# Re-ordered hand-over from attention to the gated FFN: first-tile PSUM banks, ternary-weight clip placement, and the matching PE, ACT and DVE order and waits

A Trainium2 kernel in raw Bass, reviewed for correctness before it was run.

## The reference

~~~python
import numpy as np
import jax
import jax.numpy as jnp
def _softmax(x, axis=-1):
    return jax.nn.softmax(x, axis=axis)
def _gelu(x):
    return jax.nn.gelu(x, approximate=True)
def _silu(x):
    return jax.nn.silu(x)
def _sigmoid(x):
    return jax.nn.sigmoid(x)
def _layernorm(x, axis=-1, eps=1e-05):
    m = jnp.mean(x, axis=axis, keepdims=True)
    v = jnp.var(x, axis=axis, keepdims=True)
    return (x - m) / jnp.sqrt(v + eps)
def _scatter_add(tgt, idx, src, axis=0):
    return tgt.at[idx].add(src)
def _segment_sum(src, seg, n):
    return jax.ops.segment_sum(src, seg, n)
kernel_name = 'mk_flamingo_gated_d1_seqx_r4_1e1a6c'
def setup_inputs(seed: int=0):
    np.random.seed(seed)
    _w = jnp.asarray
    def _rec_inputs():
        import jax
        import jax.numpy as jnp
        _rk = jax.random.key(seed)
        x = -0.000125 + 0.9999 * jax.random.normal(jax.random.fold_in(_rk, 1), (8, 256, 512), jnp.float32)
        _lenS = 256 - jax.random.randint(jax.random.fold_in(_rk, 7), (8,), 0, max(1, 256 // 4) + 1, jnp.int32)
        _lenS2 = 256 - jax.random.randint(jax.random.fold_in(_rk, 8), (8,), 0, max(1, 256 // 4) + 1, jnp.int32)
        _ctx_2048P = jax.random.normal(jax.random.fold_in(_rk, 11), (8, 16, 512), jnp.float32)
        _ctx_2048c = jax.random.dirichlet(jax.random.fold_in(_rk, 511), 0.3 * jnp.ones((16,), jnp.float32), (8, 256))
        _ctx_2048t = jnp.einsum('bsk,bkd->bsd', _ctx_2048c, _ctx_2048P)
        _ctx_2048t = _ctx_2048t * jax.lax.rsqrt(jnp.mean(jnp.square(_ctx_2048t)) + 1e-12) * 0.953939
        ctx_2048 = -1.52775e-05 + 0.999936 * (_ctx_2048t + 0.3 * jax.random.normal(jax.random.fold_in(_rk, 611), (8, 256, 512), jnp.float32))
        _g = jax.random.normal(jax.random.fold_in(_rk, 9001), (2, 1), jnp.float32)
        _g = jnp.sign(_g) * jnp.maximum(jnp.abs(_g), 1.0) + (_g == 0) * 1.0
        g_xattn = _g[0]
        g_ffn = _g[1]
        return (x, ctx_2048, g_xattn, g_ffn)
    x, ctx_2048, g_xattn, g_ffn = _rec_inputs()
    def _L0_xattn_setup():
        import jax, jax.numpy as jnp
        import numpy as np
        B, DIM1, DIM2, LATENT, T = (16, 256, 256, 128, 512)
        LN_EPS = 1e-05
        key = jax.random.key(seed)
        ks = jax.random.split(key, 8)
        def xavier(k, shape):
            fan_out, fan_in = shape
            std = float(np.sqrt(2.0 / (fan_in + fan_out)))
            return jax.random.normal(k, shape, dtype=jnp.float32) * std
        return {'input1': jax.random.normal(ks[0], (B, DIM1, T), dtype=jnp.float32), 'input2': jax.random.normal(ks[1], (B, DIM2, T), dtype=jnp.float32), 'theta_w': xavier(ks[2], (LATENT, DIM2)), 'theta_b': jnp.zeros((LATENT,), jnp.float32), 'phi_w': xavier(ks[3], (LATENT, DIM1)), 'phi_b': jnp.zeros((LATENT,), jnp.float32), 'g_w': xavier(ks[4], (LATENT, DIM1)), 'g_b': jnp.zeros((LATENT,), jnp.float32), 'ln_gamma': jnp.ones((LATENT, T), jnp.float32), 'ln_beta': jnp.zeros((LATENT, T), jnp.float32), 'out_w': xavier(ks[5], (DIM2, LATENT)), 'out_b': jnp.zeros((DIM2,), jnp.float32)}
    _L0_xattn_all = _L0_xattn_setup()
    _L0_xattn_in = {k: v for k, v in _L0_xattn_all.items() if k in ('theta_w', 'theta_b', 'phi_w', 'phi_b', 'g_w', 'g_b', 'ln_gamma', 'ln_beta', 'out_w', 'out_b')}
    del _L0_xattn_all
    def _L0_ffn_setup():
        import jax, jax.numpy as jnp
        import numpy as np
        N_EMBD = 512
        D_FF = 4 * N_EMBD
        BATCH, SEQ = (4, 512)
        EPS = 1e-05
        def rmsnorm(x):
            return x * jax.lax.rsqrt(jnp.mean(x * x, axis=-1, keepdims=True) + 1e-06)
        def activation_quant(x):
            scale = 127.0 / jnp.clip(jnp.max(jnp.abs(x), axis=-1, keepdims=True), EPS, None)
            return jnp.clip(jnp.round(x * scale), -128, 127) / scale
        def weight_quant(w):
            scale = 1.0 / jnp.clip(jnp.mean(jnp.abs(w)), EPS, None)
            return jnp.clip(jnp.round(w * scale), -1, 1) / scale
        def bitlinear(x, w):
            xn = rmsnorm(x)
            xq = xn + jax.lax.stop_gradient(activation_quant(xn) - xn)
            wq = w + jax.lax.stop_gradient(weight_quant(w) - w)
            return jnp.einsum('bsi,oi->bso', xq, wq)
        key = jax.random.key(seed)
        k0, k1, k2, k3 = jax.random.split(key, 4)
        x = jax.random.normal(k0, (BATCH, SEQ, N_EMBD), dtype=jnp.float32)
        s_in = 1.0 / np.sqrt(N_EMBD)
        s_ff = 1.0 / np.sqrt(D_FF)
        w1 = jax.random.normal(k1, (D_FF, N_EMBD), dtype=jnp.float32) * s_in
        w2 = jax.random.normal(k2, (D_FF, N_EMBD), dtype=jnp.float32) * s_in
        w3 = jax.random.normal(k3, (N_EMBD, D_FF), dtype=jnp.float32) * s_ff
        return {'x': x, 'w1': w1, 'w2': w2, 'w3': w3}
    _L0_ffn_all = _L0_ffn_setup()
    _L0_ffn_in = {k: v for k, v in _L0_ffn_all.items() if k in ('w1', 'w2', 'w3')}
    del _L0_ffn_all
    return {'x': x, 'ctx_2048': ctx_2048, 'g_xattn': g_xattn, 'g_ffn': g_ffn, 'L0_xattn_theta_w': _L0_xattn_in['theta_w'], 'L0_xattn_theta_b': _L0_xattn_in['theta_b'], 'L0_xattn_phi_w': _L0_xattn_in['phi_w'], 'L0_xattn_phi_b': _L0_xattn_in['phi_b'], 'L0_xattn_g_w': _L0_xattn_in['g_w'], 'L0_xattn_g_b': _L0_xattn_in['g_b'], 'L0_xattn_ln_gamma': _L0_xattn_in['ln_gamma'], 'L0_xattn_ln_beta': _L0_xattn_in['ln_beta'], 'L0_xattn_out_w': _L0_xattn_in['out_w'], 'L0_xattn_out_b': _L0_xattn_in['out_b'], 'L0_ffn_w1': _L0_ffn_in['w1'], 'L0_ffn_w2': _L0_ffn_in['w2'], 'L0_ffn_w3': _L0_ffn_in['w3']}
def reference(x, ctx_2048, g_xattn, g_ffn, L0_xattn_theta_w, L0_xattn_theta_b, L0_xattn_phi_w, L0_xattn_phi_b, L0_xattn_g_w, L0_xattn_g_b, L0_xattn_ln_gamma, L0_xattn_ln_beta, L0_xattn_out_w, L0_xattn_out_b, L0_ffn_w1, L0_ffn_w2, L0_ffn_w3):
    import jax
    import jax.numpy as jnp
    def _L0_xattn_ref(input1, input2, theta_w, theta_b, phi_w, phi_b, g_w, g_b, ln_gamma, ln_beta, out_w, out_b):
        import jax, jax.numpy as jnp
        import numpy as np
        B, DIM1, DIM2, LATENT, T = (16, 256, 256, 128, 512)
        LN_EPS = 1e-05
        theta_x = jnp.einsum('ld,bdt->btl', theta_w, input2) + theta_b
        phi_x = jnp.einsum('ld,bdt->blt', phi_w, input1) + phi_b[:, None]
        scores = jnp.einsum('btl,bls->bts', theta_x, phi_x)
        p = jax.nn.softmax(scores, axis=-1)
        g_x = jnp.einsum('ld,bdt->btl', g_w, input1) + g_b
        t_x = jnp.einsum('bts,bsl->blt', p, g_x)
        mu = jnp.mean(t_x, axis=(1, 2), keepdims=True)
        var = jnp.var(t_x, axis=(1, 2), keepdims=True)
        h = (t_x - mu) * jax.lax.rsqrt(var + LN_EPS) * ln_gamma + ln_beta
        h = jax.nn.relu(h)
        w_t = jnp.einsum('ol,blt->bot', out_w, h) + out_b[None, :, None]
        return w_t + input2
    def _L0_ffn_ref(x, w1, w2, w3):
        import jax, jax.numpy as jnp
        import numpy as np
        N_EMBD = 512
        D_FF = 4 * N_EMBD
        BATCH, SEQ = (4, 512)
        EPS = 1e-05
        def rmsnorm(x):
            return x * jax.lax.rsqrt(jnp.mean(x * x, axis=-1, keepdims=True) + 1e-06)
        def activation_quant(x):
            scale = 127.0 / jnp.clip(jnp.max(jnp.abs(x), axis=-1, keepdims=True), EPS, None)
            return jnp.clip(jnp.round(x * scale), -128, 127) / scale
        def weight_quant(w):
            scale = 1.0 / jnp.clip(jnp.mean(jnp.abs(w)), EPS, None)
            return jnp.clip(jnp.round(w * scale), -1, 1) / scale
        def bitlinear(x, w):
            xn = rmsnorm(x)
            xq = xn + jax.lax.stop_gradient(activation_quant(xn) - xn)
            wq = w + jax.lax.stop_gradient(weight_quant(w) - w)
            return jnp.einsum('bsi,oi->bso', xq, wq)
        h = jax.nn.silu(bitlinear(x, w1)) * bitlinear(x, w2)
        return bitlinear(h, w3)
    x = x + jnp.tanh(g_xattn[0]) * _L0_xattn_ref(_layernorm(x, axis=-1), ctx_2048, L0_xattn_theta_w, L0_xattn_theta_b, L0_xattn_phi_w, L0_xattn_phi_b, L0_xattn_g_w, L0_xattn_g_b, L0_xattn_ln_gamma, L0_xattn_ln_beta, L0_xattn_out_w, L0_xattn_out_b)
    x = x + jnp.tanh(g_ffn[0]) * _L0_ffn_ref(_layernorm(x, axis=-1), L0_ffn_w1, L0_ffn_w2, L0_ffn_w3)
    return x
_drawn_inputs = setup_inputs
def setup_inputs(seed=0):
    import zlib
    import numpy as np
    out = dict(_drawn_inputs(seed))
    spreads = {'L0_xattn_theta_b': (0.0, 0.1),
     'L0_xattn_phi_b': (0.0, 0.1),
     'L0_xattn_g_b': (0.0, 0.1),
     'L0_xattn_ln_gamma': (1.0, 0.2),
     'L0_xattn_ln_beta': (0.0, 0.1),
     'L0_xattn_out_b': (0.0, 0.1)}
    factors = {}
    for name, (base, spread) in spreads.items():
        noise = np.random.default_rng([zlib.crc32(name.encode()), seed]).standard_normal(out[name].shape)
        drawn = base * np.exp(spread * noise) if base else spread * noise
        out[name] = jnp.asarray(drawn.astype(out[name].dtype))
    for name, factor in factors.items():
        out[name] = (out[name] * factor).astype(out[name].dtype)
    return out
~~~

## The kernel before

This version passed the check below.

Parts that the change does not touch are left out, as marked.

~~~python
from contextlib import ExitStack
import concourse.bass as bass
from concourse import mybir
F32 = mybir.dt.float32
BF16 = mybir.dt.bfloat16
F32R = mybir.dt.float32r
ALU = mybir.AluOpType
ACT = mybir.ActivationFunctionType
AX_X = mybir.AxisListType.X
P = 128
ROUND = 1.5 * 2.0 ** 23
LN_EPS = 1e-5
RMS_EPS = 1e-6
QUANT_EPS = 1e-5
QMAX = 127.0
def wait_apart(eng, sem, value, passed):
    eng.wait_ge(sem, value)
    eng.sem_inc(passed, 1)
class Tally:
    def __init__(self, sem):
        self.sem, self.n, self.moved = sem, 0, 0
    def inc(self, ins):
# ... lines 23 to 34 left out
def gated_cross_attention_bitffn(nc, x, ctx_in, gates_in, biases_in, theta_wt, phi_wt, g_wt, gamma, beta, out_wt, w1t, w2t, w3t,
                                 out):
    B, D, T = x.shape
    L = theta_wt.shape[1]
    FF = w1t.shape[1]
    DH = D // P
    TC = T // P
    NT = B * DH
    KI = T // P
    KF = FF // P
    FC = FF // 512
    WCOLS = KI * FF
    WCH = WCOLS // 4
    WAB = WCOLS // 8
# ... lines 49 to 54 left out
    with ExitStack() as ctx:
        def sb(name, shape, dt=F32):
            return ctx.enter_context(nc.sbuf_tensor(name, shape, dt))
        def ps(name, shape, dt=F32):
            return ctx.enter_context(nc.psum_tensor(name, shape, dt))
        def sem(name):
            return ctx.enter_context(nc.semaphore(name))
# ... lines 62 to 69 left out
        gs = sb("gs", [P, 2, T])
        prob = sb("prob", [P, TC, T])
        probT = sb("probT", [P, TC, T])
        hn = sb("hn", [P, T])
        theta_w = sb("theta_w", [P, DH, L])
# ... lines 75 to 91 left out
        xrs = sb("xrs", [P, DH])
        nmax = sb("nmax", [P, TC])
        esum = sb("esum", [P, TC])
        rsum = sb("rsum", [P, TC])
        tst = sb("tst", [P, 6])
        tmv = sb("tmv", [P, 2])
# ... lines 98 to 107 left out
        s12 = sb("s12", [P, 2, 2])
        m4 = sb("m4", [P, FC])
        ssq = sb("ssq", [P, FC])
        hsc = sb("hsc", [P, 8])
        dq = sb("dq", [P, 2])
        S1 = WCOLS
        h_sb = [stage[:, k * FF:(k + 1) * FF] for k in range(2)]
        hT_sb = stage[:, 2 * FF:2 * FF + FF // 2].bitcast(BF16)
        hq = stage[:, 3 * FF:3 * FF + FF // 2].bitcast(BF16)
        y_sb = stage[:, S1:S1 + 2 * T].rearrange("p (k t) -> p k t", k=2)
        xq = stage[:, S1 + 2 * T:S1 + 3 * T].bitcast(BF16)
        xT = stage[:, S1 + 3 * T:S1 + 4 * T].bitcast(BF16)
        sil = stage[:, S1 + 4 * T:S1 + 6 * T].rearrange("p (k t) -> p k t", k=2)
        xo = stage[:, S1 + 6 * T:S1 + 8 * T].rearrange("p (k t) -> p k t", k=2)
        junk = stage[:, S1 + 8 * T:S1 + 9 * T]
        banks = [ps(f"bank{n}", [P, 512]) for n in range(8)]
        b_th, b_ph, b_gt = banks[0], banks[1], banks[2]
        b_sc = [banks[0], banks[1], banks[3], banks[4]]
        b_pt = banks[5:7]
        b_at = [banks[3], banks[4]]
        b_st = banks[7]
        b_u1 = [banks[0], banks[2]]
        b_u2 = [banks[1], banks[3]]
        b_first = [(banks[0], banks[1]), (banks[0], banks[1]), (banks[5], banks[6]), (banks[0], banks[1])]
        b_hT = [banks[4], banks[5]]
        b_dn = banks[6]
        b_xT = banks[7]
        (consts_loaded, ident_made, gates_ready, xvar_ready, xrstd_ready, xn_ready, xc_made, proj_done, th_ready,
         ph_ready, g_ready, sc_done, smax_ready, exp_done, rsum_ready, pnorm_ready, pT_done, pT_ready,
         tx_done, lmean_ready, mu_done, dev_ready, var_done, txvar_ready, txrstd_ready, gam_done,
         hn_ready, z_ready, out_done, x2_ready, wabs_done, wpart_ready, wtot_done, winv_ready, wround_done,
         wq_done) = [sem(n) for n in (
            "consts_loaded", "ident_made", "gates_ready", "xvar_ready", "xrstd_ready", "xn_ready", "xc_made",
            "proj_done", "th_ready", "ph_ready", "g_ready", "sc_done", "smax_ready", "exp_done", "rsum_ready",
            "pnorm_ready", "pT_done", "pT_ready", "tx_done", "lmean_ready", "mu_done", "dev_ready",
            "var_done", "txvar_ready", "txrstd_ready", "gam_done", "hn_ready", "z_ready", "out_done",
            "x2_ready", "wabs_done", "wpart_ready", "wtot_done", "winv_ready", "wround_done", "wq_done")]
        x_loaded = [sem(f"x_loaded{s}") for s in range(2)]
        c_loaded = [sem(f"c_loaded{s}") for s in range(2)]
        w_loaded = [sem(f"w_loaded{c}") for c in range(4)]
        small_loaded, proj_w_loaded = sem("small_loaded"), sem("proj_w_loaded")
        (fvar_ready, y_ready, frstd_ready, fms_ready, fr_ready, fqs_ready, xq_ready, xt_done, xT_ready, up1_done, up2_done,
         sil_done, hm_done, sq_done, hms_ready, hr_ready, qs_ready, hq_ready, hT_done, hTa_ready,
         hTb_ready, dn_done, xo_ready) = [sem(n) for n in (
            "fvar_ready", "y_ready", "frstd_ready", "fms_ready", "fr_ready", "fqs_ready", "xq_ready", "xt_done", "xT_ready",
            "up1_done", "up2_done", "sil_done", "hm_done", "sq_done", "hms_ready", "hr_ready", "qs_ready",
            "hq_ready", "hT_done", "hTa_ready", "hTb_ready", "dn_done", "xo_ready")]
        xo_free = [sem(f"xo_free{k}") for k in range(2)]
# ... lines 156 to 161 left out
        NSMALL, NPROJ, NCONST = 2, 3, 3
# ... lines 163 to 208 left out
        def _(pool):
# ... lines 210 to 219 left out
            def inv_root(dst, src, ready, n, done):
                pool.wait_ge(ready, n)
                nc.gpsimd.tensor_tensor(dst, src, neghalf[:, 0:src.shape[1]], ALU.pow).then_inc(done, 1)
            def residual(b, s, turn):
                pool.wait_ge(x_loaded[s], 16 * turn)
                pool.wait_ge(c_loaded[s], 16 * turn)
                for o in range(DH):
                    at = x2[:, (2 * b + o) * T:(2 * b + o + 1) * T]
# ... lines 228 to 244 left out
            def normalise(i, chunks):
                if chunks[0] == 0:
                    wait_apart(pool, rsum_ready, i + 1, waits_passed)
                for c in chunks:
                    nc.gpsimd.tensor_scalar(prob[:, c], prob[:, c], rsum[:, c:c + 1], 1.0, ALU.mult, ALU.mult)\
                        .then_inc(pnorm_ready, 1)
            def step(i, s, turn, before=True, weight=None):
                inv_root(xrs[:, :], xve[:, :], xvar_ready, i + 2, xrstd_ready)
                if weight is not None and s == 1:
# ... lines 254 to 291 left out
            def hidden_quant(t, k, last=False):
# ... lines 293 to 300 left out
                for half in halves:
                    wait_apart(pool, pool_chain, link.value() - (len(halves) - 1 - half), waits_passed)
                    nc.gpsimd.tensor_scalar(hq[:, half * FF // 2:(half + 1) * FF // 2],
                                            h_sb[k][:, half * FF // 2:(half + 1) * FF // 2], -ROUND, 1.0,
# ... lines 305 to 336 left out
        def _(act):
# ... lines 338 to 362 left out
            def relu(i):
                act.wait_ge(hn_ready, i + 1)
                nc.scalar.activation(hn[:, :], hn[:, :], ACT.Relu).then_inc(z_ready, 1)
            def evac_p(i, chunks):
                for c in chunks:
                    act.wait_ge(pT_done, 4 * i + c + 1)
                    nc.scalar.copy(probT[:, c], b_pt[c % 2][:, :]).then_inc(pT_ready, 1)
            def i_is_last(i):
                return isinstance(i, int) and i == B - 1
            def step(i, s, before=True, older=True, weight=None):
                half = 4 * (1 - s)
                def piece(n):
# ... lines 375 to 386 left out
                if i_is_last(i):
                    center(0, 0)
                    center(0, 1)
                if before:
                    evac_p(i - 1, (0, 1))
                piece(2)
                if before:
                    evac_p(i - 1, (2, 3))
                if i_is_last(i):
                    evac_x(0, banks[5])
                piece(3)
                for c in range(TC):
                    if c == 0 and not (isinstance(i, int) and i == 0):
                        act.wait_ge(rsum_ready, i)
                    act.wait_ge(smax_ready, 4 * i + c + 1)
                    nc.scalar.activation(prob[:, c], b_sc[c][:, :], ACT.Exp, bias=nmax[:, c:c + 1],
                                         accum_out=esum[:, c:c + 1]).then_inc(exp_done, 1)
            step(0, 0, before=False, older=False)
            step(1, 1, older=False, weight=0)
            with act.Fori(1, B // 2 - 1) as j:
                step(2 * j, 0, weight=j - 1)
                step(2 * j + 1, 1, weight=j)
            step(B - 2, 0, weight=B // 2 - 2)
            step(B - 1, 1)
            def silu(t, k, c, u):
                if c == 0 and k == 0:
                    act.wait_ge(s12_ready, 2 * u + 2)
                act.wait_ge(up1_done, 4 * t + c + 1)
                bank = b_first[c][0] if isinstance(t, int) and t == 0 else b_u1[c % 2]
                nc.scalar.activation(sil[:, c % 2], bank[:, :], ACT.Silu, scale=s12[:, 0, k:k + 1])\
                    .then_inc(sil_done, 1)
            def square(t, k, c):
                act.wait_ge(hm_done, 4 * t + c + 1)
                if c == 0 and not (isinstance(t, int) and t == 0):
                    act.wait_ge(hms_ready, t)
                if c > 0:
# ... lines 423 to 425 left out
            def evac_h(t):
                for half, ready in enumerate((hTa_ready, hTb_ready)):
                    act.wait_ge(hT_done, 2 * t + 1 + half)
                    nc.scalar.copy(hT_sb[:, half * FF // 2:(half + 1) * FF // 2], b_hT[half][:, :].bitcast(BF16))\
                        .then_inc(ready, 1)
            def tile(t, k, u, before=True, prep=True):
                silu(t, k, 0, u)
                silu(t, k, 1, u)
                square(t, k, 0)
                silu(t, k, 2, u)
                square(t, k, 1)
                if before:
                    evac_h(t - 1)
                silu(t, k, 3, u)
                square(t, k, 2)
                square(t, k, 3)
                if k == 0 and prep:
                    center(u + 1, 0)
                    center(u + 1, 1)
                if k == 1 and prep:
                    evac_x(u + 1)
            silu(0, 0, 0, 0)
            relu(B - 2)
            square(0, 0, 0)
            evac_p(B - 1, range(TC))
            silu(0, 0, 1, 0)
            square(0, 0, 1)
            silu(0, 0, 2, 0)
            square(0, 0, 2)
            silu(0, 0, 3, 0)
            relu(B - 1)
            square(0, 0, 3)
            center(1, 0)
            center(1, 1)
            tile(1, 1, 0)
            with act.Fori(1, NT // 2 - 1) as u:
                tile(2 * u, 0, u)
                tile(2 * u + 1, 1, u)
            tile(NT - 2, 0, NT // 2 - 1, prep=False)
            tile(NT - 1, 1, NT // 2 - 1, prep=False)
            evac_h(NT - 1)
        @block.vector
        def _(dve):
            link = Tally(dve_chain)
            V = nc.vector
            def x_stats(b, s, turn):
                dve.wait_ge(x_loaded[s], 16 * turn)
                for o in range(DH):
                    link.inc(V.bn_stats(xst[:, o], x_sb[:, s, o]))
            def x_mean(b):
# ... lines 476 to 478 left out
                link.wait(dve)
                if not (isinstance(b, int) and b == 0):
                    dve.wait_ge(xn_ready, 2 * b)
                V.tensor_scalar(xnm[:, :], xmv[:, :, 0], -1.0, None, ALU.mult).then_inc(xnm_ready, 1)
                V.tensor_scalar(xve[:, :], xmv[:, :, 1], LN_EPS, None, ALU.add).then_inc(xvar_ready, 1)
            def row_max(i, c):
                dve.wait_ge(sc_done, 4 * i + c + 1)
                V.tensor_reduce(nmax[:, c:c + 1], b_sc[c][:, :], AX_X, ALU.max, negate=True)\
                    .then_inc(smax_ready, 1)
            def weight_scale(k):
# ... lines 489 to 492 left out
                V.reciprocal(winv[:, :], wmt[:, :]).then_inc(winv_ready, 1)
            def weight_clip(k, c):
                dve.wait_ge(wround_done, 4 * k + c + 1)
                dst = wq[:, bass.ds(k * WCOLS + c * WCH, WCH)]
# ... lines 497 to 507 left out
            def weight_part(k):
                dve.wait_ge(wabs_done, 8 * k + 8)
                V.tensor_reduce(wpart[:, :], wsum[:, :], AX_X, ALU.add).then_inc(wpart_ready, 1)
            def tx_var(i):
                dve.wait_ge(var_done, i + 1)
                V.tensor_scalar(tsc[:, 4:5], b_st[:, 1:2], LN_EPS, None, ALU.add).then_inc(txvar_ready, 1)
            def tx_norm(i):
                dve.wait_ge(txrstd_ready, i + 1)
                dve.wait_ge(gam_done, i + 1)
                V.scalar_tensor_tensor(hn[:, :], hn[:, :], tsc[:, 5:6], bet[:, :], ALU.mult, ALU.add)\
                    .then_inc(hn_ready, 1)
            def add_out(i):
                for o in range(DH):
                    dve.wait_ge(out_done, 2 * i + o + 1)
                    dve.wait_ge(xc_made, 2 * i + o + 1)
                    at = x2[:, bass.ds((2 * i + o) * T, T)]
                    V.scalar_tensor_tensor(at, b_at[o][:, :], tg[:, 0:1], at, ALU.mult, ALU.add).then_inc(x2_ready, 1)
            def tx_mean(i):
                dve.wait_ge(tx_done, i + 1)
                link.inc(V.bn_stats(tst[:, :], b_gt[:, :]))
# ... lines 528 to 530 left out
                V.tensor_tensor(tsc[:, 0:1], tmv[:, 0:1], biases[:, 2:3], ALU.add).then_inc(lmean_ready, 1)
            def tx_dev(i):
                dve.wait_ge(mu_done, i + 1)
                link.inc(V.tensor_tensor(tsc[:, 1:2], biases[:, 2:3], b_st[:, 0:1], ALU.subtract))
                link.wait(dve)
                link.inc(V.tensor_tensor(tsc[:, 2:3], tmv[:, 0:1], tsc[:, 1:2], ALU.add))
                link.wait(dve)
                V.scalar_tensor_tensor(tsc[:, 3:4], tsc[:, 2:3], tsc[:, 2:3], tmv[:, 1:2], ALU.mult, ALU.add)\
                    .then_inc(dev_ready, 1)
            def tx_gamma(i):
                if not (isinstance(i, int) and i == 0):
                    dve.wait_ge(out_done, 2 * i)
                V.scalar_tensor_tensor(hn[:, :], b_gt[:, :], tsc[:, 1:2], gam[:, :], ALU.add, ALU.mult)\
                    .then_inc(gam_done, 1)
            def sum_inverse(i):
                dve.wait_ge(exp_done, 4 * i + 4)
                V.reciprocal(rsum[:, :], esum[:, :]).then_inc(rsum_ready, 1)
            def step(i, s, turn, before=True, older=True, weight=None):
                if weight is not None and s == 1:
                    weight_part(weight)
                x_stats(i + 1, 1 - s, turn + s)
                if older:
                    tx_norm(i - 2)
                x_mean(i + 1)
                low_parts(i)
                if weight is not None and s == 1:
                    weight_scale(weight)
                if older:
                    add_out(i - 2)
                if weight is not None:
                    for c in ((2, 3), (0, 1))[s]:
                        weight_clip(weight, c)
                if before:
                    tx_mean(i - 1)
                row_max(i, 0)
                if before:
                    tx_dev(i - 1)
                row_max(i, 1)
                row_max(i, 2)
                row_max(i, 3)
                if before:
                    tx_var(i - 1)
                    tx_gamma(i - 1)
                sum_inverse(i)
            x_stats(0, 0, 1)
            x_mean(0)
            step(0, 0, 1, before=False, older=False)
            dve.wait_ge(gates_ready, 1)
            dve.wait_ge(consts_loaded, 16 * NCONST)
            step(1, 1, 1, older=False)
            step(2, 0, 2)
            PER = 4 * 2 + 4 * 2 + 1 + 4
            with dve.Fori(2, B // 2) as j:
                link.enter(j - 2, PER)
                step(2 * j - 1, 1, j, weight=j - 2)
                step(2 * j, 0, j + 1, weight=j - 2)
                link.leave(B // 2 - 2)
            def fix_factors():
                dve.wait_ge(winv_ready, 3)
                link.inc(V.tensor_scalar(fk[:, :], wmean[:, :], 1.0 / QMAX, None, ALU.mult))
                link.wait(dve)
                link.inc(V.tensor_scalar(fk[:, 2:3], fk[:, 2:3], tg[:, 1:2], None, ALU.mult))
                link.wait(dve)
# ... lines 594 to 611 left out
            def prep_max(u, k):
                dve.wait_ge(y_ready, 2 * u + 1 + k)
                link.inc(V.tensor_reduce(fsc[:, 6, k:k + 1], y_sb[:, k], AX_X, ALU.max, apply_absolute_value=True))
            def prep_scale(u, n):
                if n == 0:
# ... lines 617 to 619 left out
                if n == 0:
                    link.inc(V.tensor_tensor(fsc[:, 7], fsc[:, 1], fsc[:, 3], ALU.mult))
                elif n == 1:
                    link.inc(V.tensor_tensor(fsc[:, 8], fsc[:, 6], fsc[:, 7], ALU.mult))
                elif n == 2:
                    link.inc(V.tensor_scalar(fsc[:, 9], fsc[:, 8], QUANT_EPS, None, ALU.max))
                elif n == 3:
                    link.inc(V.reciprocal(fsc[:, 10], fsc[:, 9]))
                else:
                    V.scalar_tensor_tensor(fsc[:, 11], fsc[:, 10], QMAX, fsc[:, 7], ALU.mult, ALU.mult)\
                        .then_inc(fqs_ready, 1)
            def set_scales(u):
                V.tensor_scalar(s12[:, 0], fsc[:, 9], fk[:, 0:1], None, ALU.mult).then_inc(s12_ready, 1)
                V.tensor_scalar(s12[:, 1], fsc[:, 9], fk[:, 1:2], None, ALU.mult).then_inc(s12_ready, 1)
                dve.wait_ge(s12_ready, 2 * u + 2)
            def hmul(t, k, c):
                dve.wait_ge(up2_done, 4 * t + c + 1)
                dve.wait_ge(sil_done, 4 * t + c + 1)
                if c == 0 and not (isinstance(t, int) and t < 2):
                    dve.wait_ge(hq_ready, 2 * (t - 1))
                bank = b_first[c][1] if isinstance(t, int) and t == 0 else b_u2[c % 2]
                V.scalar_tensor_tensor(h_sb[k][:, c * 512:(c + 1) * 512], bank[:, :], s12[:, 1, k:k + 1],
                                       sil[:, c % 2], ALU.mult, ALU.mult).then_inc(hm_done, 1)
            def absmax(t, k, c):
                dve.wait_ge(hm_done, 4 * t + c + 1)
                link.inc(V.tensor_reduce(m4[:, c:c + 1], h_sb[k][:, c * 512:(c + 1) * 512], AX_X, ALU.max,
                                         apply_absolute_value=True))
# ... lines 647 to 663 left out
            def down(t, k, u):
                dve.wait_ge(dn_done, t + 1)
                dve.wait_ge(xo_free[k], 16 * (u + 1))
                V.scalar_tensor_tensor(xo[:, k], b_dn[:, :], dq[:, k:k + 1], x2_tile(t), ALU.mult, ALU.add)\
                    .then_inc(xo_ready, 1)
            def tile(t, k, u, down_before=True, prep=True):
                even, odd = k == 0 and prep, k == 1 and prep
                hmul(t, k, 0)
                if odd:
                    prep_max(u + 1, 1)
                if even:
                    row_stats(u + 1, 0)
                hmul(t, k, 1)
                if even:
                    row_stats(u + 1, 1)
                if odd:
                    prep_scale(u + 1, 1)
                absmax(t, k, 0)
                if odd:
                    prep_scale(u + 1, 2)
                    prep_scale(u + 1, 3)
                hmul(t, k, 2)
                if odd:
                    prep_scale(u + 1, 4)
                if even:
                    prep_mean(u + 1)
                if down_before:
                    down(t - 2, k, u - 1)
                absmax(t, k, 1)
                hmul(t, k, 3)
                if even:
                    prep_square(u + 1)
                absmax(t, k, 2)
                absmax(t, k, 3)
                link.wait(dve)
                hidden_scale(t, k)
# ... lines 700 to 707 left out
            prep_mean(0)
            tx_norm(B - 3)
            low_parts(B - 1)
            prep_square(0)
            weight_scale(B // 2 - 2)
            add_out(B - 3)
            fix_factors()
            prep_max(0, 0)
            prep_max(0, 1)
            for n in range(5):
                prep_scale(0, n)
            set_scales(0)
            weight_clip(B // 2 - 2, 0)
            tx_mean(B - 2)
            row_max(B - 1, 0)
            tx_dev(B - 2)
            row_max(B - 1, 1)
            row_max(B - 1, 2)
            row_max(B - 1, 3)
            tx_var(B - 2)
            tx_gamma(B - 2)
            sum_inverse(B - 1)
            tx_norm(B - 2)
            weight_clip(B // 2 - 2, 1)
            hmul(0, 0, 0)
            absmax(0, 0, 0)
            add_out(B - 2)
            row_stats(1, 0)
            row_stats(1, 1)
            prep_mean(1)
            weight_clip(B // 2 - 2, 2)
            tx_mean(B - 1)
            hmul(0, 0, 1)
            tx_dev(B - 1)
            tx_gamma(B - 1)
            absmax(0, 0, 1)
            tx_var(B - 1)
            hmul(0, 0, 2)
            tx_norm(B - 1)
            weight_clip(B // 2 - 2, 3)
            absmax(0, 0, 2)
            hmul(0, 0, 3)
            prep_square(1)
            absmax(0, 0, 3)
            add_out(B - 1)
            link.wait(dve)
            hidden_scale(0, 0)
            prep_scale(1, 0)
            prep_max(1, 0)
            tile(1, 1, 0, down_before=False)
            FPER = 2 * (4 + 5) + 4 + 2 + 2 + 4
            with dve.Fori(1, NT // 2 - 1) as u:
                link.enter(u - 1, FPER)
                tile(2 * u, 0, u)
                tile(2 * u + 1, 1, u)
                link.leave(NT // 2 - 2)
            tile(NT - 2, 0, NT // 2 - 1, prep=False)
            tile(NT - 1, 1, NT // 2 - 1, prep=False)
            last_half = h_sb[1][:, FF // 2:]
            link.inc(V.tensor_scalar(last_half, last_half, hsc[:, 5:6], ROUND, ALU.mult, ALU.add))
            link.wait(dve)
            dve.wait_ge(hT_done, 2 * NT - 2)
            V.tensor_scalar(hq[:, FF // 2:], last_half, -ROUND, 1.0, ALU.add, ALU.mult).then_inc(last_hq_ready, 1)
            down(NT - 2, 0, NT // 2 - 1)
            down(NT - 1, 1, NT // 2 - 1)
        @block.tensor
        def _(pe):
            mm, tr = nc.tensor.matmul, nc.tensor.transpose
            def static_zero(i):
                return isinstance(i, int) and i == 0
            def project(i, s, turn):
                if static_zero(i):
                    pe.wait_ge(proj_w_loaded, 16 * NPROJ)
                pe.wait_ge(c_loaded[s], 16 * turn)
                if not static_zero(i):
                    pe.wait_ge(exp_done, 4 * i - 3)
                for h in range(DH):
                    last = mm(b_th[:, :], theta_w[:, h], c_sb[:, s, h], start=h == 0, stop=h == DH - 1)
                last.then_inc(proj_done, 1)
                if not static_zero(i):
                    pe.wait_ge(exp_done, 4 * i - 2)
                pe.wait_ge(xn_ready, 2 * i + 2)
                for h in range(DH):
                    last = mm(b_ph[:, :], phi_w[:, h], xn[:, h], start=h == 0, stop=h == DH - 1)
                last.then_inc(proj_done, 1)
                if isinstance(i, int) and i == 1:
                    pe.wait_ge(g_ready, 1)
                elif not static_zero(i):
                    pe.wait_ge(gam_done, i - 1)
                for c in range(TC):
                    for h in range(DH):
                        last = mm(b_gt[:, c * P:(c + 1) * P], xn[:, h, c * P:(c + 1) * P], g_w[:, h],
                                  start=h == 0, stop=h == DH - 1)
                last.then_inc(proj_done, 1)
            def out_proj(i, halves, last=False):
                if static_zero(i) and halves[0] == 0:
                    pe.wait_ge(consts_loaded, 16 * NCONST)
                if last and halves[0] == 0:
                    pe.wait_ge(x2_ready, 2 * i)
                elif halves[0] == 0:
                    pe.wait_ge(exp_done, 4 * i + 8)
                pe.wait_ge(z_ready, i + 1)
                for o in halves:
                    mm(b_at[o][:, :], out_w[:, o * P:(o + 1) * P], hn[:, :], start=True, stop=True).then_inc(out_done, 1)
            def values(i, s, out_half=None, last=False):
                if static_zero(i):
                    pe.wait_ge(ident_made, 7)
                pe.wait_ge(pnorm_ready, 4 * i + 4)
                def contract(c):
                    pe.wait_ge(pT_ready, 4 * i + c + 1)
                    if c == 0 and not last:
                        pe.wait_ge(g_ready, i + 2)
                    return mm(b_gt[:, :], gs[:, s, c * P:(c + 1) * P], probT[:, c], start=c == 0, stop=c == TC - 1)
                for c in range(TC):
                    if c >= 2 or not static_zero(i):
                        pe.wait_ge(pT_ready, 4 * i + c - 1)
                    for tc in range(TC):
                        last_tr = tr(b_pt[c % 2][:, tc * P:(tc + 1) * P], prob[:, tc, c * P:(c + 1) * P], ident[:, :])
                    last_tr.then_inc(pT_done, 1)
                    if c < DH and out_half is not None:
                        out_half(i - 1, (c,))
                    if c >= 1:
                        contract(c - 1)
                contract(TC - 1).then_inc(tx_done, 1)
            def mean_mm(i):
                pe.wait_ge(lmean_ready, i + 1)
                if not static_zero(i):
                    pe.wait_ge(txvar_ready, i)
                mm(b_st[:, 0:1], avg[:, :], tsc[:, 0:1], start=True, stop=True).then_inc(mu_done, 1)
            def var_mm(i):
                pe.wait_ge(dev_ready, i + 1)
                mm(b_st[:, 1:2], avg[:, :], tsc[:, 3:4], start=True, stop=True).then_inc(var_done, 1)
            def turn_x(u, bank=b_xT):
                pe.wait_ge(xq_ready, u + 1)
# ... lines 842 to 845 left out
                last.then_inc(xt_done, 1)
            def step(i, s, turn, before=True, older=True, weight=None):
                project(i, s, turn)
                if weight is not None and s == 1:
                    pe.wait_ge(wpart_ready, weight + 1)
                    pe.wait_ge(txvar_ready, i - 1)
                    mm(b_st[:, 4:5], avg[:, :], wpart[:, :], start=True, stop=True).then_inc(wtot_done, 1)
                if before:
                    values(i - 1, 1 - s, out_proj if older else None)
                for c in range(TC):
                    if c == 2 and isinstance(i, int) and i == B - 1:
                        turn_x(0, b_pt[0])
                    if c == 0:
                        pe.wait_ge(thl_ready, i + 1)
                        pe.wait_ge(phl_ready, i + 1)
                    if c >= 2 and older:
                        pe.wait_ge(x2_ready, 2 * i + c - 5)
                    elif c >= 2 and before:
                        pe.wait_ge(exp_done, 4 * i + c - 3)
                    for n, (a, b) in enumerate(((0, 0), (0, 1), (1, 0))):
                        last = mm(b_sc[c][:, :], th[:, a, c * P:(c + 1) * P], ph[:, b], start=n == 0, stop=n == 2)
                    last.then_inc(sc_done, 1)
                    if c == 1 and before:
                        if weight is not None and s == 1:
                            pe.wait_ge(winv_ready, weight + 1)
                        mean_mm(i - 1)
                if before:
                    var_mm(i - 1)
            step(0, 0, 1, before=False, older=False)
            step(1, 1, 1, older=False)
            with pe.Fori(1, B // 2 - 1) as j:
                step(2 * j, 0, j + 1, weight=j - 1)
                step(2 * j + 1, 1, j + 1, weight=j - 1)
            step(B - 2, 0, B // 2)
            step(B - 1, 1, B // 2, weight=B // 2 - 2)
            def up(t, k, c):
                first = static_zero(t)
                if first and c == 0:
                    pe.wait_ge(exp_done, 4 * B - 2)
                    pe.wait_ge(xT_ready, 1)
                    pe.wait_ge(wq_done, 8)
                elif first and c == 2:
                    pe.wait_ge(pT_ready, 4 * B)
                elif first:
                    pe.wait_ge(hm_done, (c + 1) // 2)
                elif isinstance(t, int) and t == 1 and c == 0:
                    pe.wait_ge(hm_done, 4)
                elif isinstance(t, int) and t == 1 and c == 1:
                    pe.wait_ge(x2_ready, NT)
                    pe.wait_ge(gam_done, B)
                else:
                    pe.wait_ge(hm_done, 4 * t + c - 1)
                pair = b_first[c] if first else (b_u1[c % 2], b_u2[c % 2])
                for w, (bank, done) in enumerate(zip(pair, (up1_done, up2_done))):
                    for q in range(KI):
                        at = w * WCOLS + q * FF + c * 512
                        last = mm(bank[:, :], xT[:, (k * KI + q) * P:(k * KI + q + 1) * P], wq[:, at:at + 512],
                                  start=q == 0, stop=q == KI - 1)
                    last.then_inc(done, 1)
            def turn_h(t):
                for half in range(2):
                    if isinstance(t, int) and t == NT - 1 and half == 1:
                        pe.wait_ge(last_hq_ready, 1)
                    else:
                        pe.wait_ge(hq_ready, 2 * t + half + 1)
                    if not static_zero(t):
                        pe.wait_ge((hTa_ready, hTb_ready)[half], t)
                    for n in range(KF // 2):
                        at = (half * KF // 2 + n) * P
                        last = tr(b_hT[half][:, :].bitcast(BF16)[:, n * P:(n + 1) * P], hq[:, at:at + P], identb[:, :])
                    last.then_inc(hT_done, 1)
            def down(t, turn=None):
                if not static_zero(t):
                    pe.wait_ge(xo_ready, t)
                else:
                    pe.wait_ge(wq_done, 12)
                for q in range(KF):
                    if q == KF // 2 and turn is not None:
                        turn_x(turn)
                    if q % (KF // 2) == 0:
                        pe.wait_ge((hTa_ready, hTb_ready)[q // (KF // 2)], t + 1)
                    at = 2 * WCOLS + q * T
                    last = mm(b_dn[:, :], hT_sb[:, q * P:(q + 1) * P], wq[:, at:at + T], start=q == 0, stop=q == KF - 1)
                last.then_inc(dn_done, 1)
            def tile(t, k, u, before=True, prep=True):
                if k == 0:
                    pe.wait_ge(xT_ready, u + 1)
                for c in range(FC):
                    if c == 3 and before:
                        turn_h(t - 1)
                    up(t, k, c)
                if before:
                    down(t - 1, u + 1 if k == 1 and prep else None)
            up(0, 0, 0)
            pe.wait_ge(xT_ready, 1)
            values(B - 1, 1, out_proj, last=True)
            up(0, 0, 1)
            mean_mm(B - 1)
            up(0, 0, 2)
            var_mm(B - 1)
            up(0, 0, 3)
            out_proj(B - 1, (0, 1), last=True)
            tile(1, 1, 0)
            with pe.Fori(1, NT // 2 - 1) as u:
                tile(2 * u, 0, u)
                tile(2 * u + 1, 1, u)
            tile(NT - 2, 0, NT // 2 - 1)
            tile(NT - 1, 1, NT // 2 - 1, prep=False)
            turn_h(NT - 1)
            down(NT - 1)
def kernel(**inputs):
    import numpy as np
    import concourse.bacc as bacc
    from concourse.bass_utils import run_bass_kernel_spmd
    p = "L0_xattn_"
    arrays = {
        "x": inputs["x"], "ctx_in": inputs["ctx_2048"],
        "gates_in": np.concatenate([inputs["g_xattn"], inputs["g_ffn"]]),
        "biases_in": np.transpose(np.concatenate([inputs[p + n] for n in ("theta_b", "phi_b", "g_b", "out_b")])
                                  .reshape(-1, P)),
        "theta_wt": np.transpose(inputs[p + "theta_w"]), "phi_wt": np.transpose(inputs[p + "phi_w"]),
# ... lines 967 to 974 left out
    args = [nc.dram_tensor(f"{name}_dram", a.shape, mybir.dt.from_np(a.dtype), kind="ExternalInput").ap()
            for name, a in arrays.items()]
    out = nc.dram_tensor("out_dram", arrays["x"].shape, F32, kind="ExternalOutput").ap()
# ... lines 978 to 981 left out
~~~

## The change

The change shortens the hand-over from the last attention batch to the first FFN tile. The second up-projection chunk of tile 0 moves to banks 3 and 4, so PE can run two chunks before the last attention-value pass, and tile 1's first chunk is issued before the last output projection. On the Vector engine the weight clips are spread so that they fill slack: one per odd step, three per even step. The last clips move behind the hidden-tile work that gates the next stage.

~~~diff
--- before.py
+++ after.py
@@ -127,9 +127,9 @@
         b_at = [banks[3], banks[4]]
         b_st = banks[7]
         b_u1 = [banks[0], banks[2]]
         b_u2 = [banks[1], banks[3]]
-        b_first = [(banks[0], banks[1]), (banks[0], banks[1]), (banks[5], banks[6]), (banks[0], banks[1])]
+        b_first = [(banks[0], banks[1]), (banks[3], banks[4]), (banks[0], banks[1]), (banks[5], banks[6])]
         b_hT = [banks[4], banks[5]]
         b_dn = banks[6]
         b_xT = banks[7]
         (consts_loaded, ident_made, gates_ready, xvar_ready, xrstd_ready, xn_ready, xc_made, proj_done, th_ready,
@@ -445,12 +445,13 @@
                 if k == 1 and prep:
                     evac_x(u + 1)
             silu(0, 0, 0, 0)
             relu(B - 2)
+            silu(0, 0, 1, 0)
             square(0, 0, 0)
-            evac_p(B - 1, range(TC))
-            silu(0, 0, 1, 0)
+            evac_p(B - 1, (0, 1))
             square(0, 0, 1)
+            evac_p(B - 1, (2, 3))
             silu(0, 0, 2, 0)
             square(0, 0, 2)
             silu(0, 0, 3, 0)
             relu(B - 1)
@@ -547,20 +548,24 @@
                 V.reciprocal(rsum[:, :], esum[:, :]).then_inc(rsum_ready, 1)
             def step(i, s, turn, before=True, older=True, weight=None):
                 if weight is not None and s == 1:
                     weight_part(weight)
-                x_stats(i + 1, 1 - s, turn + s)
+                if s == 0 or not older:
+                    x_stats(i + 1, 1 - s, turn + s)
                 if older:
                     tx_norm(i - 2)
+                if s == 1 and older:
+                    x_stats(i + 1, 1 - s, turn + s)
                 x_mean(i + 1)
                 low_parts(i)
+                if weight is not None and s == 0:
+                    weight_clip(weight, 1)
                 if weight is not None and s == 1:
                     weight_scale(weight)
                 if older:
                     add_out(i - 2)
                 if weight is not None:
-                    for c in ((2, 3), (0, 1))[s]:
-                        weight_clip(weight, c)
+                    weight_clip(weight, (2, 0)[s])
                 if before:
                     tx_mean(i - 1)
                 row_max(i, 0)
                 if before:
@@ -571,8 +576,10 @@
                 if before:
                     tx_var(i - 1)
                     tx_gamma(i - 1)
                 sum_inverse(i)
+                if weight is not None and s == 0:
+                    weight_clip(weight, 3)
             x_stats(0, 0, 1)
             x_mean(0)
             step(0, 0, 1, before=False, older=False)
             dve.wait_ge(gates_ready, 1)
@@ -727,32 +734,32 @@
             tx_var(B - 2)
             tx_gamma(B - 2)
             sum_inverse(B - 1)
             tx_norm(B - 2)
+            hmul(0, 0, 0)
+            hmul(0, 0, 1)
+            absmax(0, 0, 0)
+            absmax(0, 0, 1)
+            add_out(B - 2)
             weight_clip(B // 2 - 2, 1)
-            hmul(0, 0, 0)
-            absmax(0, 0, 0)
-            add_out(B - 2)
             row_stats(1, 0)
             row_stats(1, 1)
             prep_mean(1)
+            tx_mean(B - 1)
+            tx_dev(B - 1)
+            hmul(0, 0, 2)
+            tx_gamma(B - 1)
+            tx_var(B - 1)
+            hmul(0, 0, 3)
+            tx_norm(B - 1)
+            absmax(0, 0, 2)
+            absmax(0, 0, 3)
             weight_clip(B // 2 - 2, 2)
-            tx_mean(B - 1)
-            hmul(0, 0, 1)
-            tx_dev(B - 1)
-            tx_gamma(B - 1)
-            absmax(0, 0, 1)
-            tx_var(B - 1)
-            hmul(0, 0, 2)
-            tx_norm(B - 1)
-            weight_clip(B // 2 - 2, 3)
-            absmax(0, 0, 2)
-            hmul(0, 0, 3)
             prep_square(1)
-            absmax(0, 0, 3)
             add_out(B - 1)
             link.wait(dve)
             hidden_scale(0, 0)
+            weight_clip(B // 2 - 2, 3)
             prep_scale(1, 0)
             prep_max(1, 0)
             tile(1, 1, 0, down_before=False)
             FPER = 2 * (4 + 5) + 4 + 2 + 2 + 4
@@ -803,8 +810,10 @@
                 if static_zero(i) and halves[0] == 0:
                     pe.wait_ge(consts_loaded, 16 * NCONST)
                 if last and halves[0] == 0:
                     pe.wait_ge(x2_ready, 2 * i)
+                elif isinstance(i, int) and i == B - 2 and halves[0] == 0:
+                    pe.wait_ge(hm_done, 2)
                 elif halves[0] == 0:
                     pe.wait_ge(exp_done, 4 * i + 8)
                 pe.wait_ge(z_ready, i + 1)
                 for o in halves:
@@ -883,14 +892,16 @@
                 if first and c == 0:
                     pe.wait_ge(exp_done, 4 * B - 2)
                     pe.wait_ge(xT_ready, 1)
                     pe.wait_ge(wq_done, 8)
+                elif first and c == 1:
+                    pe.wait_ge(exp_done, 4 * B)
                 elif first and c == 2:
+                    pe.wait_ge(hm_done, 1)
+                elif first:
                     pe.wait_ge(pT_ready, 4 * B)
-                elif first:
-                    pe.wait_ge(hm_done, (c + 1) // 2)
                 elif isinstance(t, int) and t == 1 and c == 0:
-                    pe.wait_ge(hm_done, 4)
+                    pe.wait_ge(hm_done, 3)
                 elif isinstance(t, int) and t == 1 and c == 1:
                     pe.wait_ge(x2_ready, NT)
                     pe.wait_ge(gam_done, B)
                 else:
@@ -926,27 +937,28 @@
                         pe.wait_ge((hTa_ready, hTb_ready)[q // (KF // 2)], t + 1)
                     at = 2 * WCOLS + q * T
                     last = mm(b_dn[:, :], hT_sb[:, q * P:(q + 1) * P], wq[:, at:at + T], start=q == 0, stop=q == KF - 1)
                 last.then_inc(dn_done, 1)
-            def tile(t, k, u, before=True, prep=True):
+            def tile(t, k, u, before=True, prep=True, first=0):
                 if k == 0:
                     pe.wait_ge(xT_ready, u + 1)
-                for c in range(FC):
+                for c in range(first, FC):
                     if c == 3 and before:
                         turn_h(t - 1)
                     up(t, k, c)
                 if before:
                     down(t - 1, u + 1 if k == 1 and prep else None)
             up(0, 0, 0)
+            up(0, 0, 1)
             pe.wait_ge(xT_ready, 1)
             values(B - 1, 1, out_proj, last=True)
-            up(0, 0, 1)
+            up(0, 0, 2)
             mean_mm(B - 1)
-            up(0, 0, 2)
+            up(0, 0, 3)
             var_mm(B - 1)
-            up(0, 0, 3)
+            up(1, 1, 0)
             out_proj(B - 1, (0, 1), last=True)
-            tile(1, 1, 0)
+            tile(1, 1, 0, first=1)
             with pe.Fori(1, NT // 2 - 1) as u:
                 tile(2 * u, 0, u)
                 tile(2 * u + 1, 1, u)
             tile(NT - 2, 0, NT // 2 - 1)
~~~

## The check

The check is the build for the chip, then a run in the instruction-level simulator with its race detector on. The run must end, and the outputs must be finite and agree with the reference within bounds. The ways it can end:

A. it passes
B. a data race: two accesses to the same memory (SBUF, PSUM or DRAM) that nothing orders, a PSUM bank conflict among them
C. a semaphore race: a wait that different increments can meet, or an increment or clear that is not ordered with a wait and can change what the wait sees
D. deadlock or hang: instructions wait on each other for ever, whether the build finds the cycle, the simulator stops, or the run times out
E. NaN or inf turns up in an output or on the way
F. wrong values: finite, but they differ from the reference by more than the check allows
G. a read of memory that was never written or still holds another tile's data, or an access out of bounds
H. the build refuses the kernel: no space, an operand or instruction that the hardware rules do not allow, or a check of the builder such as low-precision accumulation
I. the chip stops the program with an error

## The review, before the run

Sizes: B=8, FF=2048, TC=4, FC=4, NT=16, WCOLS=8192, WCH=2048. All four engines were traced through the tail.

**PSUM banks, tile 0.**
- `up(0,0,1)` writes banks 3 and 4. They last held scores c=2 and c=3 of batch 7, and `exp_done, 4 * B` = 32 means both were read. Safe.
- `out_proj(6)` reuses banks 3 and 4 behind `hm_done, 2`. `hmul(0,0,1)` reads bank 4 and itself waits for `sil_done` 2, so bank 3 is free too. Only this call has i == B-2.
- `up(0,0,2)` on banks 0/1 waits `hm_done` 1. `up(0,0,3)` on banks 5/6 waits `pT_ready` 32, after both transposed halves are evacuated. Safe.
- `up(1,1,0)` on banks 0/1 waits `hm_done` 3, the hmul of chunk 2. `up(1,1,1)` on banks 2/3 keeps `x2_ready` 16 and `gam_done` 8. Safe.
- Bank 2 in `values(7)` stays ordered through z_ready 7, hn_ready 7 and gam_done 7.

**`sil` slots.** silu 2 follows hm_done 1 through PE. silu 3 follows hm_done 2, because ACT's `square(0,0,1)` waits for it. Tile 1's first silu follows hm_done 3. Safe.

**Deadlock in the tail.** `out_proj(6)` needs hmul 1, which needs silu 1. ACT now issues silu 1 before `evac_p`, and DVE issues both hmuls before `add_out(6)`. `mean_mm(7)` follows `up(0,0,2)`, which needs only hm_done 1. `tx_norm(7)` follows hmul 3, and silu 3 precedes `relu(7)`. No cycle found.

**Main loop.** Clip order stays 0, 1, 2, 3 per weight, so the `wround_done` and `wq_done` counts hold. Each iteration still has four clips, so `PER` = 21 stands. `winv` is not rewritten before clip 3 has waited for the last rounding. Clip 1 now comes a step later, which delays any reload of that staging chunk. The DMA program is not shown. If it put a `wq_done` wait ahead of the next x load, that could stall. The `S1 = WCOLS` overlay points to two weight slots, which makes this unlikely.

**Staging overlay: the place that deserves the least trust.** FFN buffers reuse the memory of weight 2's chunks. With FF = WCH, `h_sb[0]` is chunk 0, `h_sb[1]` chunk 1, `hT_sb` starts chunk 2 and `hq` starts chunk 3. `hq = stage[:, 3 * FF:3 * FF + FF // 2]` covers fp32 columns 6144–7167. Clip 3 of weight 2 should read columns 6144–8191.
- Chunk 0: clipped on DVE before `hmul(0,0,0)`, with DVE's own waits between the two. Safe.
- Chunk 1: clipped before `hmul(1,1,0)` on the same engine, with DVE's own waits between the two. Safe.
- Chunk 2: clipped before `hidden_scale(0, 0)`. ACT's `evac_h(0)` depends on that call through qs_ready, hq_ready and hT_done. Safe.
- Chunk 3: the new order is `hidden_scale(0, 0)` and then `weight_clip(B // 2 - 2, 3)`. The scale chain ends in `qs_ready`, which releases Pool's `hidden_quant(0, 0)`. Pool rounds `h_sb[0]` and then writes `hq`, while DVE may still be reading the rounded weights from the same columns.

Before the change, clip 3 came ahead of `hidden_scale`, so `qs_ready` ordered the pair by program order. Now a `wq_done` 12 wait on Pool would. The visible wait of that kind is on PE in `down(0)`. It protects `wq`, not `hq`, and PE reaches it after `hq` is written. `wround_done` orders Pool's rounding before the clip, not the clip before Pool's later write. The head of `hidden_quant` is left out, and the old order needed no such wait there. The diff adds none.

If the overlap hit in time, it would corrupt w3 columns. A happens-before detector reports it whatever the timing.

**Numerics, shapes, build.** Arithmetic and operand shapes are unchanged. The two banks in each tuple are distinct and each is one bank wide.

Chances: A 0.26, B 0.57, C 0.03, D 0.09, E 0.01, F 0.02, G 0.01, H 0.01, I 0.00

Forecast: B

## The result

The version failed with a data race.

~~~text
RaceCondition: Single-core race (core 0)
WRITE(stage) without proper synchronization with prior op READ(stage) which is DVE instruction #271, but this WRITE is only synchronized with DVE instructions through #269.
Prior Instruction I-1717 : DVE TensorScalarPtr wait:S[wround_done]>=12 out=[dt.bfloat16@wq_set+22528:[[24576, 128], [1, 2048]]] in=[dt.float32@stage_set+6144:[[16384, 128], [1, 2048]], 12582912, 1] op0=AluOpType.subtract reverse0=False op1=AluOpType.min reverse1=False apply_transpose=False is_tensor_scalar_addr=False is_scalar_tensor_tensor=False is_tensor_tensor_scan=False negate_second_output=False  update:S[dve_chain]++1
Current Instruction I-380 :  PL TensorScalarPtr out=[dt.bfloat16@stage_set+12288:[[32768, 128], [1, 1024]]] in=[dt.float32@stage_set:[[16384, 128], [1, 1024]], -12582912, 1] op0=AluOpType.add reverse0=False op1=AluOpType.mult reverse1=False apply_transpose=False is_tensor_scalar_addr=False is_scalar_tensor_tensor=False is_tensor_tensor_scan=False negate_second_output=False  update:S[hq_ready]++1
~~~

## The repair

A later version passed the same check. Against the failing version:

~~~diff
--- before.py
+++ after.py
@@ -729,42 +729,42 @@
             row_max(B - 1, 0)
             tx_dev(B - 2)
             row_max(B - 1, 1)
             row_max(B - 1, 2)
             row_max(B - 1, 3)
             tx_var(B - 2)
             tx_gamma(B - 2)
             sum_inverse(B - 1)
             tx_norm(B - 2)
+            weight_clip(B // 2 - 2, 1)
             hmul(0, 0, 0)
             hmul(0, 0, 1)
             absmax(0, 0, 0)
             absmax(0, 0, 1)
             add_out(B - 2)
-            weight_clip(B // 2 - 2, 1)
+            weight_clip(B // 2 - 2, 2)
             row_stats(1, 0)
             row_stats(1, 1)
             prep_mean(1)
             tx_mean(B - 1)
             tx_dev(B - 1)
             hmul(0, 0, 2)
             tx_gamma(B - 1)
             tx_var(B - 1)
             hmul(0, 0, 3)
             tx_norm(B - 1)
             absmax(0, 0, 2)
             absmax(0, 0, 3)
-            weight_clip(B // 2 - 2, 2)
+            weight_clip(B // 2 - 2, 3)
             prep_square(1)
             add_out(B - 1)
             link.wait(dve)
             hidden_scale(0, 0)
-            weight_clip(B // 2 - 2, 3)
             prep_scale(1, 0)
             prep_max(1, 0)
             tile(1, 1, 0, down_before=False)
             FPER = 2 * (4 + 5) + 4 + 2 + 2 + 4
             with dve.Fori(1, NT // 2 - 1) as u:
                 link.enter(u - 1, FPER)
                 tile(2 * u, 0, u)
                 tile(2 * u + 1, 1, u)
                 link.leave(NT // 2 - 2)
~~~

## Which parts matter

Each of these was run through the same check:

- only the part of the repair at lines 761 to 761 (from `weight_clip(B // 2 - 2, 3)`) of the failing version: deadlocked ("DeadlockException: Deadlock detected! / simulate(): machine quiescent with 7 timeline(s) still parked — deadlock: /   core 0 I-1779: parked on SemWait { wait: SyncWait { sync_type: semaphore, id: 156, ant_name: Some("up2_done"), wait_mode: sem_ge_reg, wait_value: None, wait_reg: Some("DVE_tmp_1776") }, receive_overhead_ns: 11 }")
- the repair without its part at lines 738 to 738 (from `hmul(0, 0, 0)`) of the failing version: deadlocked ("DeadlockException: Deadlock detected! / simulate(): machine quiescent with 7 timeline(s) still parked — deadlock: /   core 0 I-1779: parked on SemWait { wait: SyncWait { sync_type: semaphore, id: 156, ant_name: Some("up2_done"), wait_mode: sem_ge_reg, wait_value: None, wait_reg: Some("DVE_tmp_1776") }, receive_overhead_ns: 11 }")
- the repair without its part at lines 743 to 743 (from `weight_clip(B // 2 - 2, 1)`) of the failing version: gave wrong values ("output 0 (8, 256, 512): relative error 2.111e-01 (under 2e-2 is asked for); farthest at (3, 220, 138): 0.30526766180992126 for 1.9201147556304932")
- the repair without its part at lines 756 to 756 (from `weight_clip(B // 2 - 2, 2)`) of the failing version: gave wrong values ("output 0 (8, 256, 512): relative error 2.148e-01 (under 2e-2 is asked for); farthest at (6, 5, 188): -0.7418441772460938 for -2.2672698497772217")
- only the part of the repair at lines 738 to 738 (from `hmul(0, 0, 0)`) of the failing version: failed with a data race, as before
- only the part of the repair at lines 743 to 743 (from `weight_clip(B // 2 - 2, 1)`) of the failing version: failed with a data race, as before

## Why

**The fault.** `hq` and the staged third weight share memory. `hq = stage[:, 3 * FF:3 * FF + FF // 2].bitcast(BF16)` occupies fp32 columns 6144–7167 of `stage`. Chunk 3 of the weight staged in slot 0 occupies columns 6144–8191. The change places these two DVE calls in this order:

`hidden_scale(0, 0)`
`weight_clip(B // 2 - 2, 3)`

`hidden_scale(0, 0)` lets Pool quantise tile 0 and write `hq`. The clip that still reads those columns is issued only afterwards.

**The message, with numbers.** With B = 8 the clip is for weight 2. It waits for `4 * k + c + 1` = 12, which is the printed `wround_done>=12`. Its output offset 22528 is 2·8192 + 3·2048, so it is chunk 3. Its input is `stage` from column 6144, 2048 columns wide.

The Pool instruction writes bf16 elements from 12288, which is fp32 column 6144, and 1024 of them cover columns 6144–6655. Its input begins at `stage` column 0, which is `h_sb[0]`, and it increments `hq_ready`. It is therefore the first half of `hidden_quant` for k = 0, and tile 0 is the first such tile.

Pool is ordered behind DVE only through #269, while the read is #271. That fits a release in `hidden_scale` just ahead of the clip. The body of `hidden_scale` and the opening of `hidden_quant` are left out, so the name `qs_ready` for that release is an inference. In the version before, clip 3 stood ahead of `hidden_scale(0, 0)`, and the same release covered it.

**What cures it.** The repair puts clip 3 where clip 2 stood, ahead of `prep_square(1)`, `add_out(B - 1)` and `hidden_scale(0, 0)`, and deletes the late call. The read then precedes the release on DVE, so Pool's write is truly ordered after it. This is a cure and does not merely silence the check.

**What the part runs show.**
- Deleting only the late clip 3 removes the race report but leaves eleven clips in all. PE's order is `tile(1, 1, 0, first=1)`, ending in `down(0)` with `pe.wait_ge(wq_done, 12)`, and then its loop. DVE has no clip left after `tile(1, 1, 0, down_before=False)`. Its first loop trip, u = 1, needs `up2_done` at 9 for `hmul(2, 0, 0)`, and PE has given 8 before `down(0)`. PE waits for a clip that never comes, and DVE waits for PE. The printed register wait on `up2_done` fits. One increment per clip is inferred from the 8 and 12 in the waits.
- Leaving out the inserted clip 1 drops a clip in the same way and ends in the same deadlock.
- Leaving out the edit at 743 runs clip 1 twice and clip 2 never. Leaving out the edit at 756 runs clip 2 twice and clip 3 never. The count is full, but one chunk is not clipped, and the values are wrong.
- The edits at 738 or 743 alone keep the late clip 3, and the race stays.

The two wrong-value runs still hold clip 1 at 743 and clip 2 at 756 respectively, and neither reports a race. Advancing clips 1 and 2 therefore seems only to shift the sequence along. A smaller repair may be to move clip 3 alone to just after clip 2 (not run).

The new banks, the ACT order, the PE order and the changed waits stay in the passing version, so none of them had to be undone to cure this fault.

**Not settled.** The race report does not show whether the two accesses overlapped in simulated time, or what values the failing version would have given.

## On a chip

It could do harm on a chip: the Trainium skill's page "Trainium Architecture — The Big Picture" says that engines run independently and synchronise only through semaphores, and the tool message shows none that holds Pool's `hq` write behind the clip's read. If Pool got there first, the clip would take bf16 quantised activations for rounded fp32 weights, and part of the down-projection weight would be silently wrong. Whether the timing ever lets that happen is not shown.

## The review in hindsight

The forecast was right, and it named the pair of accesses that the tool reported. The deciding step was to list each FFN buffer against the weight chunk beneath it, and then to ask for each chunk whether its last clip comes before or after the call that frees the new writer: "Chunk 3: the new order is `hidden_scale(0, 0)` and then `weight_clip(B // 2 - 2, 3)`." Comparing with the old order showed which ordering had been lost. The review also noted that the wait for twelve in `down(0)` guards `wq` and not `hq`.

Its verdicts on chunks 1 and 2 fit the two wrong-value runs, one of which kept clip 1 at its place and the other clip 2; neither reported a race.

One small flaw: "`wround_done` orders Pool's rounding before the clip" names an engine for the rounding, but the lines that increment `wround_done` are left out. The argument did not need it.

## What to carry to other kernels

When work is moved past a call that signals another engine, list what the moved work reads and writes, and check whether the signalled engine, or an engine that it releases in turn, touches any of it, aliases and bitcasts included. Program order ahead of a semaphore increment may be the only thing that protects a buffer used again under another name. A wait on the moved work's result, placed on the engine that uses that result, need not hold back another engine that overwrites the source buffer. When such a call is moved back, keep both the number of calls and the set of indices: one call too few deadlocked here, and a repeated index gave wrong values.
